# A change to a kernel

A Trainium2 kernel in raw Bass. Each change is traced through the code before it is run; then its result is given, and at the end why.

## The inputs

The reference program's inputs, by name, type and shape:

~~~text
L0_attn_x: bfloat16 [2, 1024, 256]
L0_attn_W_qkv: bfloat16 [256, 768]
L0_attn_b_qkv: bfloat16 [768]
L0_attn_W_out: bfloat16 [256, 256]
L0_attn_b_out: bfloat16 [256]
L0_ffn_router_w: float32 [16, 256]
L0_ffn_expert_bias: float32 [16]
L0_ffn_gate_proj: float32 [16, 256, 224]
L0_ffn_up_proj: float32 [16, 256, 224]
L0_ffn_down_proj: float32 [16, 224, 256]
L1_attn_Wq: float32 [256, 256]
L1_attn_Wk: float32 [256, 256]
L1_attn_Wv: float32 [256, 256]
L1_attn_Wf: float32 [32, 256]
L1_attn_bf: float32 [32]
L1_attn_Wo: float32 [256, 256]
L1_ffn_w_gate: int8 [256, 1024]
L1_ffn_w_up: int8 [256, 1024]
L1_ffn_w_down: int8 [1024, 256]
L1_ffn_s_gate: float32 [1024]
L1_ffn_s_up: float32 [1024]
L1_ffn_s_down: float32 [256]
~~~

## The kernel

This version passes the check below. Parts that the changes do not touch are left out, as marked.

~~~python
from contextlib import ExitStack
import concourse.bass as bass
from concourse import mybir
ALU = mybir.AluOpType
ACT = mybir.ActivationFunctionType
F32 = mybir.dt.float32
BF16 = mybir.dt.bfloat16
I8 = mybir.dt.int8
I32 = mybir.dt.int32
P = 128
B = 2
S = 1024
D = 256
T = B * S // P
TB = S // P
KC = D // P
EPS = 1e-5
E = 16
# ... lines 19 to 26 left out
MASKED = -1e30
class Core:
# ... lines 29 to 32 left out
    def sb(self, name, shape, dt):
        return self.ctx.enter_context(self.nc.sbuf_tensor(f"{self.tag}_{name}", shape, dt))
    def ps(self, name, shape, dt):
        return self.ctx.enter_context(self.nc.psum_tensor(f"{self.tag}_{name}", shape, dt))
    def sem(self, name):
        s = Core.semaphores.enter_context(self.nc.semaphore(f"{self.tag}_{name}"))
        Core.counted.append(s)
        return s
def clear(nc):
    with nc.Block() as block:
        @block.gpsimd
        def _(pool):
            for s in Core.counted:
# ... lines 46 to 52 stand in the diff
        block = ctx.enter_context(nc.Block())
# ... lines 54 to 61 stand in the diff
            act.dma_start(mask[:], a["mask"]).then_inc(loaded, 16)
            act.wait_ge(ident_loaded, 16)
            nc.scalar.copy(ident_b[:], ident_f[:]).then_inc(rounded, 1)
            act.wait_ge(rounded, 1)
class Norm:
# ... lines 67 to 81 left out
    def signals(self):
        self.counted, self.chain, self.std_ready, self.less_done, self.normed, self.half_set = (
            self.c.sem(n) for n in ("counted", "chain", "std_ready", "less_done", "normed", "half_set"))
# ... lines 85 to 124 left out
def normalise(nc, tag, x, xT=None, ident=None, dt=None, res=None, out=None):
    with ExitStack() as ctx:
        c = Core(nc, ctx, tag)
        added = c.sem("added")
        if res is not None:
            x_in, y, first = res
# ... lines 131 to 137 left out
        if out is not None:
            stored = c.sem("stored")
        block = ctx.enter_context(nc.Block())
        @block.gpsimd
        def _(pool):
            if res is not None:
                first.root(pool)
            if xT is not None:
                second.root(pool)
        @block.vector
        def _(dve):
            if res is not None:
# ... lines 150 to 154 left out
                for t in range(T + 1):
                    if t < T:
                        if first.rounded:
                            first.tile(dve, t, y[:, t, :], yn[:, t, :])
# ... lines 159 to 175 left out
            def _(pe):
                for g in range(T // per):
                    pe.wait_ge(second.normed, per * (g + 1))
                    if g >= 2:
                        pe.wait_ge(copied, g - 1)
                    for k in range(KC):
                        for i in range(per):
                            last = nc.tensor.transpose(turned[:, g % 2, k, i, :],
                                                       xn[:, per * g + i, k * P:(k + 1) * P], ident[:])
                    last.then_inc(turn_done, 1)
        @block.scalar
        def _(act):
            if res is not None and not first.rounded:
                for t in range(T):
                    first.tile_on_act(act, t, y[:, t, :], yn[:, t, :])
            if xT is not None:
                for g in range(T // per):
                    act.wait_ge(turn_done, g + 1)
                    nc.scalar.copy(xT[:, :, g * per * P:(g + 1) * per * P],
                                   turned[:, g % 2].rearrange("p k i n -> p k (i n)")).then_inc(copied, 1)
                act.wait_ge(copied, T // per)
        if out is not None:
            @block.sync
            def _(sp):
                o = out.rearrange("b (t p) d -> p (b t) d", p=P)
                for g in range(NG):
# ... lines 202 to 208 stand in the diff
        w_sb = c.sb("w", [P, KC, 3 * D], BF16)
        b_sb = c.sb("b", [P, 2 * KC], BF16)
        bq = c.sb("bq", [P, 2 * KC], F32)
        bv_sb = c.sb("bv", [P, D], BF16)
        qk = c.sb("qk", [P, 2 * KC, B * S], BF16)
        raw = c.sb("raw", [P, 4, 512], BF16)
# ... lines 215 to 222 stand in the diff
            sp.dma_start(w_sb[:], w.rearrange("(k p) n -> p k n", p=P)).then_inc(loaded, 16)
            sp.dma_start(b_sb[:], b[0:2 * D].rearrange("(c p) -> p c", p=P), allow_slow_non_contiguous=True).then_inc(loaded, 16)
            sp.dma_start(bv_sb[:], bv[0:1, :].broadcast_to([P, D])).then_inc(loaded, 16)
            for ch in range(2 * KC):
                rows = (q_rows if ch < KC else k_rows)
                for s in range(B):
                    sp.wait_ge(qk_ready, 4 * ch + 2 * s + 2)
                    sp.dma_start(rows[s * D + (ch % KC) * P:s * D + (ch % KC + 1) * P, :],
                                 qk[:, ch, s * S:(s + 1) * S]).then_inc(stored, 16)
            sp.wait_ge(stored, 16 * 2 * KC * B)
        @block.tensor
        def _(pe):
            pe.wait_ge(loaded, 48)
            for ch in range(2 * KC):
                for n in range(4):
                    i = 4 * ch + n
                    if i >= 4:
                        pe.wait_ge(raw_ready, i - 3)
                    for k in range(KC):
                        last = nc.tensor.matmul(acc[:, i % 4, :], w_sb[:, k, ch * P:(ch + 1) * P],
                                                xT[:, k, n * 512:(n + 1) * 512], start=(k == 0), stop=(k == KC - 1))
                    last.then_inc(acc_ready, 1)
            for t in range(T):
                if t >= 2:
                    pe.wait_ge(vraw_ready, t - 1)
                for k in range(KC):
# ... lines 249 to 254 stand in the diff
                act.wait_ge(acc_ready, i + 1)
                if i >= 4:
                    act.wait_ge(qk_ready, i - 3)
                nc.scalar.mul(raw[:, i % 4, :], acc[:, i % 4, :], 0.25 if i // 4 < KC else 1.0).then_inc(raw_ready, 1)
            for t in range(T):
                act.wait_ge(v_acc, t + 1)
                if t >= 2:
                    act.wait_ge(v_ready, t - 1)
                nc.scalar.copy(vraw[:, t % 2, :], vacc[:, t % 2, 0:D]).then_inc(vraw_ready, 1)
        @block.vector
        def _(dve):
            dve.wait_ge(loaded, 48)
            nc.vector.tensor_scalar(bq[:, 0:KC], b_sb[:, 0:KC], 0.25, None, ALU.mult).then_inc(bias_ready, 1)
            nc.vector.tensor_copy(bq[:, KC:2 * KC], b_sb[:, KC:2 * KC]).then_inc(bias_ready, 1)
            dve.wait_ge(bias_ready, 2)
            for i in range(8 * KC):
                ch = i // 4
                dve.wait_ge(raw_ready, i + 1)
                nc.vector.tensor_scalar(qk[:, ch, (i % 4) * 512:(i % 4 + 1) * 512], raw[:, i % 4, :], bq[:, ch:ch + 1],
                                        None, ALU.add).then_inc(qk_ready, 1)
            for t in range(T):
                dve.wait_ge(vraw_ready, t + 1)
# ... lines 277 to 282 left out
RING = 4
PR = 12
AHEAD = 3
HW = 32
# ... lines 287 to 291 left out
        for qb, h in ((e // 2, e % 2), (e // 2 + TB // 2, 1 - e % 2)):
# ... lines 293 to 295 left out
CHUNKS = row_chunks()
# ... lines 297 to 300 left out
def exp_steps():
    steps = []
    for half in range(2):
        for kb in range(4 * half + 4):
            q0 = max(kb, 4 * half) * P
            for h in range(2):
                steps.append((h, kb, q0, (half + 1) * 512 - q0, kb >= 4 * half))
    return steps
# ... lines 309 to 314 stand in the diff
        for h in range(2):
            out.append((qb, h, at))
            at += (qb + 1) * P
    return out, at
# ... lines 319 to 329 stand in the diff
        turned_sb = c.sb("turned_sb", [P, 4, S], BF16)
        mx = c.sb("mx", [P, 2, NI], BF16)
        total = c.sb("total", [P, 2, NI], F32)
# ... lines 333 to 337 left out
        names = ("sc_ready", "maxed", "less_max", "exp_done", "summed", "inv_ready", "p_ready", "turn_done", "pv_done", "o_free", "v_ready", "mark")
        (sc_ready, maxed, less_max, exp_done, summed, inv_ready, p_ready, turn_done, pv_done, o_free,
         v_ready, mark) = (c.sem(n) for n in names)
        copied = (c.sem("copied_even"), c.sem("copied_odd"))
        qk_loaded = (c.sem("qk_loaded0"), c.sem("qk_loaded1"))
        block = ctx.enter_context(nc.Block())
        main = units // 2 - 1
        def rounds(eng, slot):
            with eng.Fori(0, main, 1) as r:
                slot(r, 0, False)
                slot(r, 1, False)
            slot(main, 0, False)
            slot(main, 1, True)
        def after(r, j):
            return (r, 1) if j == 0 else (r + 1, 0)
        def copy_turned(eng, copy, r, j, e):
# ... lines 354 to 356 left out
            eng.wait_ge(pv_done, 2 * NI * r + n + 1)
            copy(turned_sb[:, e % 4, 0:w], turned[:, e % 2, 0:w]).then_inc(copied[e % 2], 1)
        @block.sync
        def _(sp):
            def load(r, j):
# ... lines 362 to 368 stand in the diff
                for j in range(2):
                    sp.wait_ge(sc_ready, 2 * NI * r + NI * (j + 1))
                    load(r + 1, j)
        @block.tensor
        def _(pe):
            pe.sem_inc(turn_done, 2 * NI)
            pe.sem_inc(pv_done, 4)
            def scores(r, j, e):
                qb, h, _ = ITEMS[e]
                n = NI * j + e
                if e == 0:
                    pe.wait_ge(qk_loaded[j], 64 * (r + 1))
                pe.wait_ge(maxed, 2 * NI * r + n + 1)
# ... lines 382 to 389 stand in the diff
                n = NI * j + e
                pe.wait_ge(p_ready, 2 * NI * r + n + 1)
                pe.wait_ge(copied[e % 2], NI * r + n // 2 + 1)
                for kb in range(qb + 1):
                    last = nc.tensor.transpose(turned[:, n % 2, kb * P:(kb + 1) * P],
                                               rows[:, j, at + kb * P:at + (kb + 1) * P], ident_b[:])
                last.then_inc(turn_done, 1)
            def values(r, j, e):
                qb, h, _ = ITEMS[e]
                n = NI * j + e
                if e == 0:
                    pe.wait_ge(v_ready, 2 * r + j + 1)
# ... lines 402 to 407 left out
                last.then_inc(pv_done, 1)
            for e in range(NI):
                scores(0, 0, e)
            def slot(r, j, last):
                for e in range(NI + 4):
                    if not last and e < NI:
                        scores(*after(r, j), e)
                    if 2 <= e < NI + 2:
                        turn(r, j, e - 2)
                    if e >= 4:
                        values(r, j, e - 4)
            rounds(pe, slot)
        @block.scalar
        def _(act):
            act.sem_inc(summed, 2)
            act.sem_inc(o_free, 2)
            def exp(r, j, e):
                qb, h, at = ITEMS[e]
# ... lines 426 to 428 left out
            def total_of(r, j, e):
                qb, h, at = ITEMS[e]
# ... lines 431 to 439 left out
            def slot(r, j, last):
                for e in range(NI + 2):
                    if not last and 1 <= e <= NI:
                        total_of(*after(r, j), e - 1)
                    if e - 2 in ACT_TURNED:
                        copy_turned(act, nc.scalar.copy, r, j, e - 2)
                    if not last and e < NI:
                        exp(*after(r, j), e)
                finish(r, j)
# ... lines 449 to 455 left out
        def _(pool):
            def copy_v(r, j):
                nc.gpsimd.tensor_copy(v_sb[:, j], v_units[:, 2 * r + j]).then_inc(v_ready, 1)
            copy_v(0, 0)
            def slot(r, j, last):
                if not last:
                    pool.wait_ge(pv_done, 2 * NI * r + NI * j + 4)
                    pool.sem_inc(mark)
                    copy_v(*after(r, j))
            rounds(pool, slot)
        @block.vector
        def _(dve):
# ... lines 468 to 470 left out
            def maximum(r, j, e):
                qb, h, at = ITEMS[e]
# ... lines 473 to 481 left out
            def less(r, j, e):
                qb, h, at = ITEMS[e]
# ... lines 484 to 493 left out
            def scale(r, j, e):
                qb, h, at = ITEMS[e]
# ... lines 496 to 500 left out
            def slot(r, j, last):
                for e in range(NI + 2):
# ... lines 503 to 512 left out
                        less(*after(r, j), e)
                    if e == 1:
                        inverse(r, j)
# ... lines 516 to 522 stand in the diff
        v_sb = c.sb("v", [P, RING, TB, 2, HW], dt)
        oT = c.sb("oT", [2 * HW, 2, S], F32)
        odd = c.sb("odd", [2 * HW, 2, S], F32)
        probs = c.sb("probs", [P, PR, 512], dt)
        unread = c.sb("unread", [P, SLOTS, 512], BF16)
        mx = c.sb("mx", [P, 2, 2, TB, 2], F32)
        mcol = c.sb("mcol", [P, 2, TB, 2, 64], BF16)
        row = c.ps("row", [P, SLOTS, 512], F32)
# ... lines 531 to 539 stand in the diff
        block = ctx.enter_context(nc.Block())
        main = units // RING - 1
        def rounds(eng, slot):
            with eng.Fori(0, main, 1) as g:
                for j in range(RING):
                    slot(g, j, 2)
            for j in range(RING):
                slot(main, j, min(2, RING - 1 - j))
# ... lines 548 to 550 left out
        def _(sp):
            def load(u, j):
                k_load(sp, u, k_sb[:, j], qk_loaded[j])
                q_load(sp, u, q_sb[:, j], qk_loaded[j])
            def store(u, j, g):
                sp.wait_ge(added, RING * g + j + 1)
                for h in range(2):
                    sp.dma_start(o_rows[bass.ds((u * 2 + h) * (hd + 1), hd + 1), :],
# ... lines 559 to 564 stand in the diff
                if type(g) is not int or j + 3 < RING:
                    sp.wait_ge(st_ready, NS * RING * g + NS * j + 2)
                    load(RING * g + (j + 3), (j + 3) % RING)
                store(RING * g + j, j, g)
            rounds(sp, slot)
            for k in range(2):
                sp.wait_ge(stored[k], STORED * (units // 2 + 1))
        @block.tensor
        def _(pe):
            pe.sem_inc(pv_done, PR)
            def row_chunk(g, j, i):
                qb, h, lo, w = CHUNKS[i]
                if i == 0:
                    pe.wait_ge(qk_loaded[j], 16 * loads * (g + 1))
                if i == SLOTS - 1 and (j or type(g) is not int or g):
                    pe.wait_ge(max_added, RING * g + j)
                pe.wait_ge(row_free, NC * RING * g + NC * j + i + 1)
                nc.tensor.matmul(row[:, i % SLOTS, 0:w], q_sb[:, j, qb * P:(qb + 1) * P],
                                 k_sb[:, j, h, lo:lo + w], start=True, stop=True).then_inc(row_ready, 1)
            def turn_max(g, j):
                pe.wait_ge(m_parts, 3 * RING * g + 3 * j + 3)
                pe.wait_ge(row_free, NC * RING * g + NC * (j + 1) + SLOTS)
                turned_bank = row[:, SLOTS - 1].bitcast(BF16)
                for qb in range(TB):
                    last = nc.tensor.transpose(turned_bank[:, qb * P:(qb + 1) * P],
                                               mcol[:, j % 2, qb].rearrange("p h r -> p (h r)"), ident_b[:])
                last.then_inc(turned, 1)
            def scores(g, j, s):
                h, kb, q0, w, diag = STEPS[s]
                n = NS * j + s
# ... lines 595 to 606 stand in the diff
                    pe.wait_ge(v_ready, RING * g + j + 1)
# ... lines 608 to 613 stand in the diff
                    at = HW * (2 * (kb % 2) + h)
                    last = nc.tensor.matmul(o[at:at + HW, half, q:q + w], v_sb[:, j, kb, h, :],
                                            probs[:, (NS * j + s) % PR, 0:w], start=(kb < 2), stop=(kb >= 4 * half + 2),
                                            skip_group_check=True)
                last.then_inc(pv_done, 4)
            def later(g, j, left, what):
                for i in what:
                    if i == TURN:
                        if left:
                            turn_max(*after(g, j, 1))
                    elif i >= NC // 2:
                        if left:
# ... lines 626 to 631 stand in the diff
                row_chunk(0, 1, i)
            turn_max(0, 0)
            for i in range(SLOTS - 1, NC // 2):
                row_chunk(0, 1, i)
            for s in range(AHEAD):
                scores(0, 0, s)
            def slot(g, j, left):
                for four in range(NS // 4):
                    for i in range(4):
                        s = 4 * four + i + AHEAD
                        if s < NS:
                            scores(g, j, s)
# ... lines 644 to 650 stand in the diff
            act.sem_inc(exp_done, AHEAD)
            act.sem_inc(o_free[0], 1)
            act.wait_ge(o_clear, 1)
            def copy_first(g, j):
                act.wait_ge(pv_done, NS * RING * g + NS * j + FIRST_HALF + PR)
                act.wait_ge(stored[j % 2], STORED * (RING // 2) * g + STORED * (j // 2 + 1))
                nc.scalar.copy(oT[:, j % 2, 0:512], o[0:2 * HW, 0, :])
                nc.scalar.copy(odd[:, j % 2, P:512], o[2 * HW:4 * HW, 0, P:512]).then_inc(o_free[0], 1)
            def copy_second(g, j):
                act.wait_ge(pv_done, NS * RING * g + NS * j + PR)
                nc.scalar.copy(oT[:, (j + 1) % 2, 512:S], o[0:2 * HW, 1])
                nc.scalar.copy(odd[:, (j + 1) % 2, 512:S], o[2 * HW:4 * HW, 1]).then_inc(o_free[1], 1)
            def slot(g, j, left):
                for s in range(NS):
                    h, kb, q0, w, _ = STEPS[s]
                    n = NS * j + s
                    act.wait_ge(st_ready, NS * RING * g + n + 1)
                    act.wait_ge(pv_done, NS * RING * g + NS * j + 4 * (s // 4 + 1))
                    nc.scalar.activation(probs[:, n % PR, 0:w], st[:, n % AHEAD, 0:w], ACT.Exp).then_inc(exp_done, 1)
                    if s == 3:
                        copy_second(g, j)
                    if s == 12:
                        copy_first(g, j)
# ... lines 674 to 676 left out
        def _(pool):
            def copy_v(u, j):
                nc.gpsimd.tensor_copy(v_sb[:, j % RING, :, :, 0:hd + 1], v_units[:, u]).then_inc(v_ready, 1)
            def add_odd(g, j):
                pool.wait_ge(o_free[1], RING * g + j + 2)
                pool.sem_inc(mark)
                to = oT[0:2 * HW, j % 2, P:S]
                nc.gpsimd.tensor_tensor(out=to, in0=to, in1=odd[:, j % 2, P:S], op=ALU.add).then_inc(added, 1)
# ... lines 685 to 697 stand in the diff
            nc.vector.memset(o[:, 1], 0.0).then_inc(o_clear, 1)
            nc.vector.memset(mcol[:], 0.0).then_inc(m_clear, 1)
            dve.wait_ge(m_clear, 1)
            def max_of(g, j, i):
                qb, h, lo, w = CHUNKS[i]
                at = S - (qb + 1) * P + lo
                dve.wait_ge(row_ready, NC * RING * g + NC * j + i + 1)
                dve.wait_ge(row_free, NC * RING * g + NC * j + i + 1)
                dve.sem_inc(mark)
                nc.vector.tensor_tensor_reduce(
                    out=unread[:, i % SLOTS, 0:w], in0=row[:, i % SLOTS, 0:w], in1=mask[:, at:at + w], scale=1.0,
                    scalar=-3e38, op0=ALU.add, op1=ALU.max,
                    accum_out=mx[:, j % 2, lo // 512, qb, h:h + 1]).then_inc(row_free, 1)
            def parts_of_max(g, j):
                m, top = mcol[:, j % 2], mx[:, j % 2, 0]
                n = 3 * RING * g + 3 * j
                dve.wait_ge(row_free, NC * RING * g + NC * (j + 1) + SLOTS)
# ... lines 715 to 717 left out
                nc.vector.tensor_scalar(m[:, :, :, m_row], top, -1.0, None, ALU.mult).then_inc(m_parts, 1)
                dve.wait_ge(m_parts, n + 2)
                nc.vector.scalar_tensor_tensor(out=m[:, :, :, m_row + 1], in0=top, scalar=-1.0,
                                               in1=m[:, :, :, m_row], op0=ALU.mult, op1=ALU.subtract).then_inc(m_parts, 1)
# ... lines 722 to 733 left out
            def slot(g, j, left):
# ... lines 735 to 747 left out
def project_out(nc, tag, att, w, bias, y, norm, ident):
    per = 4
    with ExitStack() as ctx:
# ... lines 751 to 754 left out
        raw_ready = c.sem("raw_ready")
# ... lines 756 to 758 left out
        loaded, turn_done, attT_ready, acc_ready, y_ready = (
            c.sem(n) for n in ("loaded", "turn_done", "attT_ready", "acc_ready", "y_ready"))
        block = ctx.enter_context(nc.Block())
        @block.sync
        def _(sp):
            sp.dma_start(w_sb[:], w.rearrange("(k p) n -> p k n", p=P)).then_inc(loaded, 16)
            sp.dma_start(b_sb[:], bias[0:1, :].broadcast_to([P, D])).then_inc(loaded, 16)
# ... lines 766 to 791 left out
        def _(act):
            for g in range(T // per):
                act.wait_ge(turn_done, g + 1)
                if g >= 2:
                    act.wait_ge(acc_ready, per * (g - 1))
                nc.scalar.copy(attT[:, g % 2], turned[:, g % 2]).then_inc(attT_ready, 1)
# ... lines 798 to 811 left out
def project_rows(nc, tag, o_rows, w, of_head, y, norm):
    hd = D // H1
    pieces = B * S // 512
    rows = o_rows.rearrange("(b k h r) n -> b k h r n", b=B, k=KC, r=hd + 1)
    with ExitStack() as ctx:
# ... lines 817 to 823 left out
        w_loaded, head_loaded, sums_loaded, inverted, spread, divided, acc_ready, y_ready = (c.sem(n) for n in (
            "w_loaded", "head_loaded", "sums_loaded", "inverted", "spread", "divided", "acc_ready", "y_ready"))
        loaded = [c.sem(f"loaded{n}") for n in range(pieces)]
        block = ctx.enter_context(nc.Block())
        def load(eng, n, k):
            b, lo = n // 2, n % 2 * 512
            eng.dma_start(o[:, n, k, :], rows[b, k, :, 0:hd, lo:lo + 512]).then_inc(loaded[n], 16)
        @block.sync
        def _(sp):
            sp.dma_start(sums[:], o_rows.rearrange("(h r) n -> h r n", r=hd + 1)[:, hd, :]).then_inc(sums_loaded, 16)
            for n in range(pieces):
                load(sp, n, 0)
        @block.scalar
        def _(act):
            act.dma_start(head_sb[:], of_head).then_inc(head_loaded, 16)
            for n in range(pieces):
                load(act, n, 1)
                if n == 0:
                    act.dma_start(w_sb[:], w.rearrange("(k p) n -> p k n", p=P)).then_inc(w_loaded, 16)
            for t in range(T):
                act.wait_ge(acc_ready, t + 1)
                nc.scalar.copy(y[:, t, :], acc[:, t % 2, 0:D]).then_inc(y_ready, 1)
        @block.vector
        def _(dve):
            dve.wait_ge(sums_loaded, 16)
            for half in range(2):
                at = slice(half * 512, (half + 1) * 512)
# ... lines 851 to 888 left out
def router(nc, xT, rw, bias, wts):
    with ExitStack() as ctx:
# ... lines 891 to 903 left out
        loaded, split_done, acc_ready, chain, ex_ready = (
            c.sem(n) for n in ("loaded", "split_done", "acc_ready", "chain", "ex_ready"))
        block = ctx.enter_context(nc.Block())
        @block.sync
        def _(sp):
            sp.dma_start(r_sb[:], rw.rearrange("(k p) e -> p k e", p=P)).then_inc(loaded, 16)
            sp.dma_start(b_sb[:], bias[0:1, :].broadcast_to([P, E])).then_inc(loaded, 16)
        @block.tensor
        def _(pe):
            pe.wait_ge(split_done, 4)
            for t in range(T):
                for n in range(3 * KC):
                    last = nc.tensor.matmul(acc[:, t, :], xT[:, n % KC, t * P:(t + 1) * P],
                                            parts[:, n // KC, n % KC, :], start=(n == 0), stop=(n == 3 * KC - 1))
            last.then_inc(acc_ready, 1)
        @block.scalar
        def _(act):
            act.wait_ge(chain, 3)
            nc.scalar.activation(ex[:], lm[:], ACT.Exp).then_inc(ex_ready, 1)
        @block.vector
        def _(dve):
            dve.wait_ge(loaded, 32)
            def step(i, ins):
# ... lines 927 to 952 left out
def experts(nc, xT, wts, gate, up, down, y, norm):
    with ExitStack() as ctx:
# ... lines 955 to 970 left out
        block = ctx.enter_context(nc.Block())
        main = E // 2 - 1
# ... lines 973 to 975 left out
        def rounds(eng, expert):
            with eng.Fori(0, main, 1) as r:
                expert(r, 0, False)
                expert(r, 1, False)
            expert(main, 0, False)
            expert(main, 1, True)
# ... lines 982 to 1000 left out
        def _(pool):
            def split(r, j, first):
# ... lines 1003 to 1008 left out
                def step(i, ins):
# ... lines 1010 to 1058 left out
        def _(act):
            def expert(r, j, last):
                for m in range(8):
                    n = 8 * j + m
                    act.wait_ge(gu_ready, 16 * r + n + 1)
                    act.wait_ge(act_ready, 16 * r + n + 1)
                    nc.scalar.activation(th[:, n % 2, :], gu[0:IC, n % 2, 0, :], ACT.Tanh, scale=0.5).then_inc(th_ready, 1)
            rounds(act, expert)
# ... lines 1067 to 1106 left out
def qkv1(nc, xT, wq, wk, wv, wf, bf, q_rows, k_rows, c_rows, v_units, k_sb):
    hd = D // H1
    with ExitStack() as ctx:
# ... lines 1110 to 1128 left out
        loaded, acc_ready, qf_ready, split_done, v_acc, v_out, f_acc, gates, f_chain, c_stored, set_ones = (c.sem(n) for n in names)
        stored = [c.sem("stored_a"), c.sem("stored_b")]
        block = ctx.enter_context(nc.Block())
# ... lines 1132 to 1203 left out
        def _(dve):
            def gate_step(i):
# ... lines 1206 to 1212 left out
                elif i == 1:
                    ins = nc.vector.tensor_tensor(out=zr[:], in0=za[:], in1=zr[:], op=ALU.add)
# ... lines 1215 to 1220 left out
                elif i == 3 + B:
                    ins = nc.vector.tensor_tensor(out=crest[:], in0=nsum[:], in1=cparts[:, 0], op=ALU.subtract)
                elif i == 4 + B:
                    ins = nc.vector.tensor_copy(cparts[:, 1], crest[:])
                else:
                    ins = nc.vector.tensor_tensor(out=cparts[:, 2], in0=crest[:], in1=cparts[:, 1], op=ALU.subtract)
                ins.then_inc(f_chain, 1)
            for n in range(16):
# ... lines 1229 to 1233 left out
                def step(i, ins):
# ... lines 1235 to 1243 left out
        def _(pool):
            nc.gpsimd.memset(ones[:], 1.0).then_inc(set_ones, 1)
            nc.gpsimd.memset(v_units[:, :, :, :, hd:hd + 1], 1.0).then_inc(set_ones, 1)
            nc.gpsimd.memset(k_sb[:], 0.0).then_inc(set_ones, 1)
            pool.wait_ge(set_ones, 3)
def int8_mlp(nc, xT, wg, wu, wdn, sg, su, sd, y, norm):
    with ExitStack() as ctx:
# ... lines 1251 to 1270 left out
        block = ctx.enter_context(nc.Block())
        @block.sync
        def _(sp):
            sp.dma_start(raw[:, 0], wg.rearrange("(k p) n -> p k n", p=P)).then_inc(g_loaded, 16)
            sp.dma_start(raw[:, 1], wu.rearrange("(k p) n -> p k n", p=P)).then_inc(u_loaded, 16)
            sp.dma_start(rawd[:], wdn.rearrange("(k p) n -> p k n", p=P)).then_inc(d_loaded, 16)
            sp.dma_start(s_sb[:, 0], sg.rearrange("(c p) -> p c", p=P), allow_slow_non_contiguous=True).then_inc(s_loaded, 16)
            sp.dma_start(s_sb[:, 1], su.rearrange("(c p) -> p c", p=P), allow_slow_non_contiguous=True).then_inc(s_loaded, 16)
            sp.dma_start(sd_sb[:], sd[0:1, :].broadcast_to([P, D])).then_inc(s_loaded, 16)
# ... lines 1280 to 1331 left out
        def _(pool):
            pool.wait_ge(d_loaded, 16)
            nc.gpsimd.tensor_copy(wd_sb[:], rawd[:].bitcast(I8)).then_inc(wd_ready, 1)
# ... lines 1335 to 1352 left out
        def _(dve):
# ... lines 1354 to 1383 left out
            for g in range(NG):
                for i in range(GT):
# ... lines 1386 to 1390 left out
                    nc.vector.tensor_tensor(out=y[:, n, :], in0=dn[:, n % 4, 0:D], in1=sd_sb[:], op=ALU.mult).then_inc(y_ready, 1)
                    if n:
                        dve.wait_ge(y_ready, n)
# ... lines 1394 to 1400 stand in the diff
          for n, r in (("q1_rows", B * D), ("k1_rows", B * D), ("c1_rows", B * H1))}
    data = 6 * hd
    with ExitStack() as ctx:
        c1 = Core(nc, ctx, "l1")
        v_units = c1.sb("v_units", [P, units, TB, 2, hd + 1], F32)
        k_sb = c1.sb("k", [P, RING, 2, S], BF16)
        o_rows = nc.dram_tensor("o1_rows", (B * H1 * (hd + 1), S), F32, kind="Internal").ap()
        with ExitStack() as s:
            xT = Core(nc, s, "l1").sb("xT", [P, KC, B * S], F32)
# ... lines 1410 to 1413 left out
        def part_rows(sp, u, of_head, src, sem, at, first, count, repeat=False):
            planes = src.rearrange("(a r) n -> a r n", a=3)
            for h in range(2):
                rows = planes[first:first + (1 if repeat else count), bass.ds(u * (2 * hd) + h * hd, hd), :]
                if repeat:
                    rows = rows.broadcast_to([count, hd, S])
                sp.dma_start(of_head(h)[64 * h + hd * at:64 * h + hd * (at + count), :], rows).then_inc(sem, 16)
        def q_load(sp, u, q, sem):
            part_rows(sp, u, lambda h: q, dr["q1_rows"], sem, 0, 0, 3, True)
# ... lines 1423 to 1429 stand in the diff
            part_rows(sp, u, lambda h: k[:, h], dr["k1_rows"], sem, 5, 0, 1)
            for h in range(2):
# ... lines 1432 to 1438 stand in the diff
        c = Core(nc, ctx, "all")
        x_sb = c.sb("x", [P, T, D], BF16)
        y = c.sb("y", [P, T, D], F32)
# ... lines 1442 to 1453 stand in the diff
            hd, heads = 16, 16
            units = B * heads // 2
# ... lines 1456 to 1466 stand in the diff
        clear(nc)
        norm = Norm(nc, Core(nc, ctx, "res"), False)
        with ExitStack() as layer:
# ... lines 1470 to 1476 stand in the diff
            clear(nc)
            norm.signals()
            int8_mlp(nc, xT, a["w_gate"], a["w_up"], a["w_down"], a["s_gate"], a["s_up"], a["s_down"], y, norm)
            normalise(nc, "r3", xf, res=(xf, y, norm), out=out)
        clear(nc)
def kernel(**inputs):
    import numpy as _np
# ... lines 1484 to 1489 left out
    arrays = {
        "x": i["L0_attn_x"], "w_qkv": i["L0_attn_W_qkv"], "b_qkv": i["L0_attn_b_qkv"],
        "b_v": i["L0_attn_b_qkv"][2 * D:].reshape(1, D), "w_out": i["L0_attn_W_out"],
        "b_out": i["L0_attn_b_out"].reshape(1, D),
        "router_w": i["L0_ffn_router_w"].T, "expert_bias": i["L0_ffn_expert_bias"].reshape(1, E),
        "gate": i["L0_ffn_gate_proj"], "up": i["L0_ffn_up_proj"], "down": i["L0_ffn_down_proj"],
        "wq": i["L1_attn_Wq"].T, "wk": i["L1_attn_Wk"].T, "wv": i["L1_attn_Wv"].T, "wf": i["L1_attn_Wf"].T,
        "wo": i["L1_attn_Wo"].T, "bf": i["L1_attn_bf"].reshape(H1, 1),
        "w_gate": i["L1_ffn_w_gate"].view(_np.int32), "w_up": i["L1_ffn_w_up"].view(_np.int32),
        "w_down": i["L1_ffn_w_down"].view(_np.int32),
# ... lines 1500 to 1510 stand in the diff
        v = _np.ascontiguousarray(v)
        feed[f"in_{name}"] = v
        aps[name] = nc.dram_tensor(f"in_{name}", v.shape, _mybir.dt.from_np(v.dtype), kind="ExternalInput").ap()
# ... lines 1514 to 1517 left out
~~~

## The check

Each version is built for the chip and then run in the instruction-level simulator with its race detector on. The run must end, and the outputs must be finite and agree with the reference within bounds. A version can fail by a data race, a semaphore race, a deadlock, NaN or inf, wrong values, a read of memory that it has not written, or a refusal by the build. The simulator fills memory that was never written with NaN and refuses most reads of bytes that still belong to an earlier tile. The race detector takes semaphore waits and drains, with what follows from them, as order. Queue order serves between TensorE's matmuls and transposes, except in the row-tile case below; on another engine it does not order a compute instruction's write after an earlier compute instruction's read, whatever the distance. It also counts as data races, when nothing orders them, two engines on one PSUM bank and 32-partition quadrant, reads included; two matmuls from different row tiles of one tiling mode into one bank and quadrant; and two Pool instructions in which different Q7 cores both read or both write the same 16 partitions, the cores being counted from each operand's start partition. A wait on an engine's compute instruction covers its earlier compute instructions. Most reads of SBUF or PSUM bytes last written under another tensor's name are refused, padding included.

## Change 1, to the kernel above

~~~diff
--- before.py
+++ after.py
@@ -46,7 +46,7 @@
                 pool.sem_clear(s)
     Core.counted.clear()
     Core.semaphores.close()
-def load_stage(nc, x_sb, ident_f, ident_b, mask, late, a):
+def load_stage(nc, x_sb, ident_f, ident_b, mask, a):
     with ExitStack() as ctx:
         c = Core(nc, ctx, "load")
         ident_loaded, loaded, rounded = (c.sem(n) for n in ("ident_loaded", "loaded", "rounded"))
@@ -54,8 +54,7 @@
         @block.sync
         def _(sp):
             sp.dma_start(x_sb[:], a["x"].rearrange("b (t p) d -> p (b t) d", p=P)).then_inc(loaded, 16)
-            sp.dma_start(late[:], a["late"]).then_inc(loaded, 16)
-            sp.wait_ge(loaded, 48)
+            sp.wait_ge(loaded, 32)
         @block.scalar
         def _(act):
             act.dma_start(ident_f[:], a["identity"]).then_inc(ident_loaded, 16)
@@ -202,7 +201,7 @@
                     sp.wait_ge(added, GT * (g + 1))
                     sp.dma_start(o[:, GT * g:GT * (g + 1), :], x[:, GT * g:GT * (g + 1), :]).then_inc(stored, 16)
                 sp.wait_ge(stored, 16 * NG)
-def qkv0(nc, xT, w, b, bv, q_rows, k_rows, v_units):
+def qkv0(nc, xT, w, b, bv, q_rows, k_rows, v_units, q_heads, k_heads):
     hd, heads = 16, 16
     with ExitStack() as ctx:
         c = Core(nc, ctx, "qkv0")
@@ -215,8 +214,8 @@
         vraw = c.sb("vraw", [P, 2, D], BF16)
         acc = c.ps("acc", [P, 4, 512], F32)
         vacc = c.ps("vacc", [P, 2, 512], F32)
-        names = ("loaded", "bias_ready", "acc_ready", "raw_ready", "qk_ready", "v_acc", "vraw_ready", "v_ready", "stored")
-        loaded, bias_ready, acc_ready, raw_ready, qk_ready, v_acc, vraw_ready, v_ready, stored = (c.sem(n) for n in names)
+        names = ("loaded", "bias_ready", "acc_ready", "raw_ready", "qk_ready", "v_acc", "vraw_ready", "v_ready", "stored", "rows_clear")
+        loaded, bias_ready, acc_ready, raw_ready, qk_ready, v_acc, vraw_ready, v_ready, stored, rows_clear = (c.sem(n) for n in names)
         block = ctx.enter_context(nc.Block())
         @block.sync
         def _(sp):
@@ -249,6 +248,11 @@
                     last = nc.tensor.matmul(vacc[:, t % 2, 0:D], xT[:, k, t * P:(t + 1) * P],
                                             w_sb[:, k, 2 * D:3 * D], start=(k == 0), stop=(k == KC - 1))
                 last.then_inc(v_acc, 1)
+        @block.gpsimd
+        def _(pool):
+            nc.gpsimd.memset(q_heads[:], 0.0).then_inc(rows_clear, 1)
+            nc.gpsimd.memset(k_heads[:], 0.0).then_inc(rows_clear, 1)
+            pool.wait_ge(rows_clear, 2)
         @block.scalar
         def _(act):
             for i in range(8 * KC):
@@ -309,6 +313,17 @@
 STEPS = exp_steps()
 NS = len(STEPS)
 FIRST_HALF = 8
+MASK_PAIRS = tuple(s for s in range(0, NS, 2) if STEPS[s][4])
+MASKS = len(MASK_PAIRS)
+def stairs():
+    out = []
+    for blk in range(TB):
+        edges = (0, 32, 64, 96) if blk < 6 else (0, 43, 86)
+        out += [(blk * P + lo, blk * P + hi, (blk + 1) * P) for lo, hi in zip(edges, edges[1:])]
+    return out
+STAIRS = len(stairs())
+def masks_by(step):
+    return sum(s < step for s in MASK_PAIRS)
 def items():
     out, at = [], 0
     for qb in range(TB):
@@ -319,11 +334,9 @@
 ITEMS, COLS = items()
 NI = len(ITEMS)
 ACT_TURNED = (1, 3, 5, 7, 9, 11)
-def rounded_attention(nc, units, hd, q_rows, k_rows, v_units, att, mask, ident_b):
+def rounded_attention(nc, units, hd, q_rows, k_rows, q_sb, k_sb, v_units, att, mask, ident_b):
     with ExitStack() as ctx:
         c = Core(nc, ctx, "a0")
-        q_sb = c.sb("q", [P, 2, S], BF16)
-        k_sb = c.sb("k", [P, 2, S], BF16)
         v_sb = c.sb("v", [P, 2, TB, 2 * hd], BF16)
         rows = c.sb("rows", [P, 2, COLS], BF16)
         unread = c.sb("unread", [P, 2, S], BF16)
@@ -362,7 +375,7 @@
                 for h in range(2):
                     at = (2 * r + j) * (2 * hd) + h * hd
                     sp.dma_start(q_sb[32 * h:32 * h + hd, j], q_rows[bass.ds(at, hd), :]).then_inc(qk_loaded[j], 16)
-                    sp.dma_start(k_sb[32 * h:32 * h + hd, j], k_rows[bass.ds(at, hd), :]).then_inc(qk_loaded[j], 16)
+                    sp.dma_start(k_sb[32 * h:32 * h + hd, j, h], k_rows[bass.ds(at, hd), :]).then_inc(qk_loaded[j], 16)
             load(0, 0)
             load(0, 1)
             with sp.Fori(0, main, 1) as r:
@@ -382,8 +395,8 @@
                 for lo in range(0, (qb + 1) * P, 512):
                     w = min(512, (qb + 1) * P - lo)
                     last = nc.tensor.matmul(sc[:, n % 2, lo // 512, 0:w],
-                                            q_sb[32 * h:32 * h + hd, j, qb * P:(qb + 1) * P],
-                                            k_sb[32 * h:32 * h + hd, j, lo:lo + w], start=True, stop=True)
+                                            q_sb[:, j, qb * P:(qb + 1) * P],
+                                            k_sb[:, j, h, lo:lo + w], start=True, stop=True)
                 last.then_inc(sc_ready, 1)
             def turn(r, j, e):
                 qb, h, at = ITEMS[e]
@@ -516,7 +529,7 @@
                         scale(r, j, 0)
                         scale(r, j, 1)
             rounds(dve, slot)
-def attention(nc, tag, units, hd, m_row, dt, q_load, k_load, loads, k_sb, v_units, o_rows, mask, late, ident_b):
+def attention(nc, tag, units, hd, m_row, dt, q_load, k_load, k_steps, loads, k_sb, v_units, o_rows, mask, ident_b):
     with ExitStack() as ctx:
         c = Core(nc, ctx, tag)
         q_sb = c.sb("q", [P, RING, S], BF16)
@@ -531,9 +544,9 @@
         st = c.ps("st", [P, AHEAD, 512], F32)
         o = c.ps("o", [4 * HW, 2, 512], F32)
         names = ("row_ready", "row_free", "turned", "max_added", "m_parts", "m_clear", "st_ready", "exp_done",
-                 "pv_done", "v_ready", "o_clear", "added", "v_clear", "mark")
+                 "pv_done", "v_ready", "o_clear", "added", "v_clear", "masked", "stairs_loaded", "mark")
         (row_ready, row_free, turned, max_added, m_parts, m_clear, st_ready, exp_done, pv_done, v_ready,
-         o_clear, added, v_clear, mark) = (c.sem(n) for n in names)
+         o_clear, added, v_clear, masked, stairs_loaded, mark) = (c.sem(n) for n in names)
         o_free = [c.sem("o_free_first"), c.sem("o_free_second")]
         stored = [c.sem("stored_a"), c.sem("stored_b")]
         qk_loaded = [c.sem(f"qk_loaded{j}") for j in range(RING)]
@@ -559,6 +572,7 @@
                                  oT[HW * h:HW * h + hd + 1, j % 2]).then_inc(stored[j % 2], 16)
             for k in range(2):
                 sp.sem_inc(stored[k], STORED)
+            k_steps(sp, k_sb, stairs_loaded)
             for j in range(3):
                 load(j, j)
             def slot(g, j, left):
@@ -595,12 +609,8 @@
                 if s == 0:
                     pe.wait_ge(max_added, RING * g + j + 1)
                 pe.wait_ge(exp_done, NS * RING * g + n + 1)
-                last = nc.tensor.matmul(st[:, n % AHEAD, 0:w], k_sb[:, j, h, kb * P:(kb + 1) * P],
-                                        q_sb[:, j, q0:q0 + w], start=True, stop=True)
-                if diag:
-                    last = nc.tensor.matmul(st[:, n % AHEAD, 0:P], ident_b[:], late[:], start=False, stop=True,
-                                            skip_group_check=True)
-                last.then_inc(st_ready, 1)
+                nc.tensor.matmul(st[:, n % AHEAD, 0:w], k_sb[:, j, h, kb * P:(kb + 1) * P],
+                                 q_sb[:, j, q0:q0 + w], start=True, stop=True).then_inc(st_ready, 1)
             def values(g, j, four):
                 half = STEPS[4 * four][2] // 512
                 if four == 0:
@@ -608,6 +618,8 @@
                 if four == half * FIRST_HALF // 4:
                     pe.wait_ge(o_free[half], RING * g + j + 1)
                 pe.wait_ge(exp_done, NS * RING * g + NS * j + 4 * (four + 1) + AHEAD)
+                if STEPS[4 * four][4]:
+                    pe.wait_ge(masked, MASKS * RING * g + MASKS * j + masks_by(4 * (four + 1)))
                 for s in range(4 * four, 4 * (four + 1)):
                     h, kb, q0, w, diag = STEPS[s]
                     q = q0 - 512 * half
@@ -626,6 +638,7 @@
                             row_chunk(*after(g, j, 1), i)
                     elif left > 1:
                         row_chunk(*after(g, j, 2), i)
+            pe.wait_ge(stairs_loaded, 32)
             for i in range(NC):
                 row_chunk(0, 0, i)
             for i in range(SLOTS - 1):
@@ -644,7 +657,9 @@
                         elif left:
                             scores(*after(g, j, 1), s - NS)
                         later(g, j, left, LATER[four][i])
-                    values(g, j, four)
+                        if i == 1 and four:
+                            values(g, j, four - 1)
+                values(g, j, NS // 4 - 1)
             rounds(pe, slot)
         @block.scalar
         def _(act):
@@ -685,13 +700,34 @@
             nc.gpsimd.memset(v_sb[:], 0.0).then_inc(v_clear, 1)
             pool.wait_ge(v_clear, 1)
             copy_v(0, 0)
-            def slot(g, j, left):
+            def causal(g, j, s):
+                n = NS * j + s
+                pool.wait_ge(exp_done, NS * RING * g + n + 2 + AHEAD)
+                pool.sem_inc(mark)
+                first = probs[:, n % PR:n % PR + 2, 0:P]
+                nc.gpsimd.affine_select(first, first, [[0, 2], [1, P]], ALU.is_ge, 0.0, base=0,
+                                        channel_multiplier=-1).then_inc(masked, 1)
+            def slot(g, j, left, before):
                 if left:
                     pool.wait_ge(pv_done, NS * RING * g + NS * j + PR)
                     pool.sem_inc(mark)
                     copy_v(RING * g + j + 1, j + 1)
-                add_odd(g, j)
-            rounds(pool, slot)
+                for s in MASK_PAIRS[:MASKS // 2]:
+                    causal(g, j, s)
+                if before is not None:
+                    add_odd(*before)
+                for s in MASK_PAIRS[MASKS // 2:]:
+                    causal(g, j, s)
+            def previous(g, j):
+                return (g, j - 1) if j else (g - 1, RING - 1)
+            for j in range(RING):
+                slot(0, j, 2, previous(0, j) if j else None)
+            with pool.Fori(1, main, 1) as g:
+                for j in range(RING):
+                    slot(g, j, 2, previous(g, j))
+            for j in range(RING):
+                slot(main, j, min(2, RING - 1 - j), previous(main, j))
+            add_odd(main, RING - 1)
         @block.vector
         def _(dve):
             dve.sem_inc(row_free, SLOTS)
@@ -1394,7 +1430,7 @@
                         norm.count(n - 1, y)
             dve.wait_ge(y_ready, T)
             norm.count(T - 1, y)
-def forget_attention(nc, a, x1, xf, y, norm, ident_f, ident_b, mask, late):
+def forget_attention(nc, a, x1, xf, y, norm, ident_f, ident_b, mask):
     hd = D // H1
     units = B * H1 // 2
     dr = {n: nc.dram_tensor(n, (3 * r, S), BF16, kind="Internal").ap()
@@ -1423,7 +1459,7 @@
             part_rows(sp, u, lambda h: q, dr["q1_rows"], sem, 3, 1, 2, True)
             part_rows(sp, u, lambda h: q, dr["q1_rows"], sem, 5, 2, 1)
             for h in range(2):
-                sp.dma_start(q[64 * h + data:64 * (h + 1), :], a["q_tail"]).then_inc(sem, 16)
+                sp.dma_start(q[64 * h + data:64 * (h + 1), :], a["q_tail"][h]).then_inc(sem, 16)
         def k_load(sp, u, k, sem):
             part_rows(sp, u, lambda h: k[:, h], dr["k1_rows"], sem, 0, 0, 3)
             part_rows(sp, u, lambda h: k[:, h], dr["k1_rows"], sem, 3, 0, 2)
@@ -1432,7 +1468,11 @@
                 sp.dma_start(k[64 * h + data:64 * h + data + 3, h, :],
                              dr["c1_rows"].rearrange("(a r) n -> a r n", a=3)[:, bass.ds(u * 2 + h, 1), :]).then_inc(sem, 16)
                 sp.dma_start(k[64 * h + data + 3:64 * h + data + 5, h, :], a["one_rows"]).then_inc(sem, 16)
-        attention(nc, "a1", units, hd, data + 3, F32, q_load, k_load, 18, k_sb, v_units, o_rows, mask, late, ident_b)
+        def k_steps(sp, k, sem):
+            for h in range(2):
+                sp.dma_start(k[64 * h + data + 5:64 * (h + 1)].rearrange("r j p n -> r (j p) n"),
+                             a["k_stairs"][h].unsqueeze(1).broadcast_to([STAIRS // 2, 2 * RING, S])).then_inc(sem, 16)
+        attention(nc, "a1", units, hd, data + 3, F32, q_load, k_load, k_steps, 18, k_sb, v_units, o_rows, mask, ident_b)
         project_rows(nc, "o1", o_rows, a["wo"], a["of_head"], y, norm)
 def program(nc, a, out):
     with ExitStack() as ctx:
@@ -1442,12 +1482,11 @@
         ident_f = c.sb("ident_f", [P, P], F32)
         ident_b = c.sb("ident_b", [P, P], BF16)
         mask = c.sb("mask", [P, S], F32)
-        late = c.sb("late", [P, P], BF16)
         xf = c.sb("xf", [P, T, D], F32)
         xT_bf = c.sb("xT_bf", [P, KC, B * S], BF16)
         q0_rows = nc.dram_tensor("q0_rows", (B * D, S), BF16, kind="Internal").ap()
         k0_rows = nc.dram_tensor("k0_rows", (B * D, S), BF16, kind="Internal").ap()
-        load_stage(nc, x_sb, ident_f, ident_b, mask, late, a)
+        load_stage(nc, x_sb, ident_f, ident_b, mask, a)
         with ExitStack() as layer:
             c0 = Core(nc, layer, "l0")
             x1 = x_sb
@@ -1456,11 +1495,13 @@
             v_units = c0.sb("v_units", [P, units, TB, 2 * hd], BF16)
             y0 = c0.sb("y0", [P, T, D], BF16)
             att = c0.sb("att", [P, TB, B * D], BF16)
+            q_heads = c0.sb("q_heads", [P, 2, S], BF16)
+            k_heads = c0.sb("k_heads", [P, 2, 2, S], BF16)
             with ExitStack() as s:
                 xT = Core(nc, s, "l0").sb("xT", [P, KC, B * S], BF16)
                 normalise(nc, "n0", x_sb, xT, ident_b, BF16)
-                qkv0(nc, xT, a["w_qkv"], a["b_qkv"], a["b_v"], q0_rows, k0_rows, v_units)
-            rounded_attention(nc, units, hd, q0_rows, k0_rows, v_units, att, mask, ident_b)
+                qkv0(nc, xT, a["w_qkv"], a["b_qkv"], a["b_v"], q0_rows, k0_rows, v_units, q_heads, k_heads)
+            rounded_attention(nc, units, hd, q0_rows, k0_rows, q_heads, k_heads, v_units, att, mask, ident_b)
             norm = Norm(nc, Core(nc, layer, "n1r"), True)
             project_out(nc, "o0", att, a["w_out"], a["b_out"], y0, norm, ident_b)
             normalise(nc, "n1", x1, xT_bf, ident_b, BF16, res=(x_sb, y0, norm))
@@ -1470,7 +1511,7 @@
             wts = Core(nc, layer, "m0").sb("wts", [P, T, E], F32)
             router(nc, xT_bf, a["router_w"], a["expert_bias"], wts)
             experts(nc, xT_bf, wts, a["gate"], a["up"], a["down"], y, norm)
-        forget_attention(nc, a, x1, xf, y, norm, ident_f, ident_b, mask, late)
+        forget_attention(nc, a, x1, xf, y, norm, ident_f, ident_b, mask)
         with ExitStack() as layer:
             xT = Core(nc, layer, "m1").sb("xT", [P, KC, B * S], F32)
             normalise(nc, "n3", xf, xT, ident_f, F32, res=(xf, y, norm))
@@ -1500,11 +1541,14 @@
         "s_gate": i["L1_ffn_s_gate"], "s_up": i["L1_ffn_s_up"], "s_down": i["L1_ffn_s_down"].reshape(1, D),
         "identity": _np.eye(P, dtype=_np.float32),
         "mask": _np.where(_np.arange(S)[None, :] - (S - P) > _np.arange(P)[:, None], _np.float32(MASKED), _np.float32(0)),
-        "late": _np.where(_np.arange(P)[None, :] < _np.arange(P)[:, None], MASKED, 0.0).astype(bf16),
         "of_head": (_np.arange(B * H1)[:, None, None, None] == _np.arange(B)[None, :, None, None] * H1
                     + (_np.arange(KC)[:, None] * P + _np.arange(P)[None, :])[None, None] // (D // H1)).astype(_np.float32),
         "one_rows": _np.ones((2, S), dtype=bf16),
-        "q_tail": _np.repeat((_np.arange(16) < 3).astype(bf16)[:, None], S, axis=1),
+        "q_tail": _np.concatenate([_np.repeat((_np.arange(5) < 3).astype(bf16)[None, :, None], 2, axis=0).repeat(S, axis=2),
+                                   _np.array([[lo <= n < hi for n in range(S)] for lo, hi, _ in stairs()]
+                                             ).astype(bf16).reshape(2, STAIRS // 2, S)], axis=1),
+        "k_stairs": _np.array([[MASKED if hi <= n < end else 0.0 for n in range(S)] for _, hi, end in stairs()]
+                              ).astype(bf16).reshape(2, STAIRS // 2, S),
     }
     feed, aps = {}, {}
     for name, v in arrays.items():
~~~

### Trace

**1. Hunks in order.**
- load_stage: `late` and its DMA go; `loaded` wait 48 becomes 32.
- qkv0: takes `q_heads`, `k_heads`; Pool memsets both, `rows_clear`.
- Constants: `MASK_PAIRS`, `MASKS`, `stairs()`, `STAIRS`, `masks_by`.
- rounded_attention: q/k come from outside; k gets a head plane; score matmuls contract 128 rows.
- attention: `k_steps`, `masked`, `stairs_loaded`; the `late` matmul goes; `values` is issued later.
- Pool: `causal` masks `probs`; `add_odd` moves one slot later.
- forget_attention: `q_tail[h]`, `k_steps`. program and kernel: allocations and host arrays.

**2. load_stage.** Increments on `loaded` are x (16) and mask (16), since ident_f uses `ident_loaded`. 32 is exact. The only printed reader of `late` was the removed matmul.

**3. Layer 0 operands.** Who fills the rows outside the heads? `memset(q_heads[:], 0.0)` and `memset(k_heads[:], 0.0)` write all 128 partitions under the same names, and Pool waits for 2 before the qkv0 block ends. The loads follow in a later block. They write q rows 0-15 and 32-47 of slot j, and k rows 0-15 in plane 0, 32-47 in plane 1. For h=0, q rows 32-47 meet zeros in k plane 0, so the product is head 0 alone. Four DMAs of 16 give the 64 that PE waits for. Reload waits `sc_ready` NI*(j+1), after the last read of slot j. Both memsets start at partition 0, so each Q7 core keeps its own partitions. The operands no longer form distinct row tiles.

**4. Space.** q_heads 4 KiB plus k_heads 8 KiB live through the layer, against 8 KiB before in the attention only; `late` returns 256 bytes. Visible tensors in rounded_attention (rows 36 KiB, turned_sb 8, about 53 common, about 36 in the layer) stay far under 208 KiB. The experts' total cannot be formed, but it does not grow: q_heads and k_heads go with layer 0.

**5. Stairs shapes.** Blocks 0-5 give 3 each, blocks 6-7 give 2 each: 18+4 = 22, half is 11. Six times hd plus 16 tail rows must be 64, so hd=8 and data=48. Rows 53-63 and 117-127 are 11 each. q_tail is (2,5,S) joined with (2,11,S), so 16 rows. k_stairs is (2,11,S), in the same order. The destination view [11,8,1024] matches broadcast [11,8,S]; j and p merge because they are adjacent.

**6. Does each head see all 22 stairs?** `k[64*h+data+5:64*(h+1)]` covers all slots and both planes, and q holds both halves, so yes. Later k loads write rows up to 52 of a half (48-50 c rows, 51-52 ones) and leave the stairs. The max rows are 51 and 52; q_tail is zero there. The addition of the max itself is left out, but `mcol` is zero elsewhere by its memset.

**7. Stair values.** Query in [lo,hi) times key in [hi,end) gives about -1e30; such keys are always later than the query. No permitted pair is touched. In max_of the mask adds another -1e30, finite in fp32.

**8. Order of the stairs.** The zeroing of k_sb ended with `set_ones` 3 in an earlier block. Two DMAs give 32; PE waits `stairs_loaded` 32 before the first row_chunk. PE is the only printed reader of k_sb in this stage.

**9. Within a stair.** Later keys inside the same 32 to 43 columns reach Exp unmasked. Can it overflow? The forget bias grows with the distance, at most 42 steps here; fp32 Exp needs about 88, or two per step. Ordinary gates of about 0.7 to 0.8 give some 35. The inputs are not printed, so this remains a data risk. A finite value is replaced, not multiplied.

**10. affine_select.** st has keys on partitions and queries on columns, and for a diagonal step q0=kb*128. The expression column minus partition, is_ge 0, keeps query>=key. Pattern [2],[128] matches `probs[:, n%12:n%12+2, 0:P]`; n is even, so the slots end by 12. SBUF fp32 on Pool touches no PSUM.

**11. Mask counts.** NS=24: steps 0-7 and 16-23 are diagonal. Pairs are 0,2,4,6,16,18,20,22, MASKS=8. masks_by gives 2, 4, 6, 8 for four=0,1,4,5. Groups 2 and 3 need none. `exp_done` starts at 3, so n+2+AHEAD covers both steps of the pair.

**12. Reuse of probs.** Exp 12 writes slot 0 after pv_done 16, which is init 12 plus values(0); values(0) waited for masked 2. Exp 16 (slot 4) needs values(1), which waited for masked 4. Pool's second mask of slot 4 follows exp 16-17, so Pool's own earlier access is also ordered by semaphores.

**13. Does delayed `values` deadlock?** values(0) is issued after scores(8), which needs exp 5. Exp 12 needs values(0); copy_first after exp 12 needs values(1), issued after scores(12), which needs exp 9. Exp 20 needs values(2), issued after scores(16), exp 13. Next unit's exp 4 needs values(4), after scores 24, exp 21. values(5) comes after scores of the next unit's step 2, which need only exp 23. Copy_second at the next s==3 needs values(5), already unblocked. No cycle.

**14. Pool order.** Slot j: wait pv_done 24j+12, requiring masks of unit j-1, already issued. Masks 0-6 need exp 7. add_odd(j-1) needs o_free[1] >= j+1, given at ACT s==3. Masks 16-22 need exp 17 onwards, whose values(1) had masked 4. First unit has no previous; in the loop, g=1,j=0 uses (0,3): wait 5. Middle g=3,j=2 uses (3,1): wait 15. Final add_odd(7,3) waits 33, the same last count the earlier code required.

**15. SP behind add_odd.** store(j) waits until Pool slot j+1; only then load(j+4) goes out, first used in PE slot j+2. PE slot j+1 uses unit j+3 at most, already loaded. copy_first(j) needs store j-2, whose add_odd ran in Pool slot j-1. Does oT or odd get overwritten early? That same stored wait covers unit j-2's add, and copy_second(j) follows copy_first(j-1), which waited for unit j-3.

**16. PSUM.** st keeps `exp_done` n+1 before slot n%3. o banks keep o_free. `start=True, stop=True` with the increment on the sole matmul is complete.

**17. Weighing.** No certain fault appears. The riskiest new access is Pool's in-place write of `probs`, closed by `pe.wait_ge(masked, ...)` before values and pv_done before exp. Residual risks are Exp range within a stair, and builder handling of `g - 1` or the broadcast. A pass is expected.

Verdict before the run: it passes the check (chance of passing: 80 in 100).

### Result

The version passed the check. It also gave the right result on a Trainium2 chip.

## Why change 1 passed

A near version produced NaN or inf:

~~~text
NonfiniteError: dt.float32@a1_st_set:[[1536, 128], [1, 384]]_acted has 623 nonfinite elements, 1.2674967447916665%
~~~

From that version to this one (the hunks that bear on the fault; 2 others are left out):

~~~diff
--- before.py
+++ after.py
@@ -316,4 +316,11 @@
 MASK_PAIRS = tuple(s for s in range(0, NS, 2) if STEPS[s][4])
 MASKS = len(MASK_PAIRS)
+def stairs():
+    out = []
+    for blk in range(TB):
+        edges = (0, 32, 64, 96) if blk < 6 else (0, 43, 86)
+        out += [(blk * P + lo, blk * P + hi, (blk + 1) * P) for lo, hi in zip(edges, edges[1:])]
+    return out
+STAIRS = len(stairs())
 def masks_by(step):
     return sum(s < step for s in MASK_PAIRS)
@@ -566,4 +573,5 @@
             for k in range(2):
                 sp.sem_inc(stored[k], STORED)
+            k_steps(sp, k_sb, stairs_loaded)
             for j in range(3):
                 load(j, j)
@@ -631,4 +639,5 @@
                     elif left > 1:
                         row_chunk(*after(g, j, 2), i)
+            pe.wait_ge(stairs_loaded, 32)
             for i in range(NC):
                 row_chunk(0, 0, i)
@@ -1451,5 +1460,5 @@
             part_rows(sp, u, lambda h: q, dr["q1_rows"], sem, 5, 2, 1)
             for h in range(2):
-                sp.dma_start(q[64 * h + data:64 * (h + 1), :], a["q_tail"]).then_inc(sem, 16)
+                sp.dma_start(q[64 * h + data:64 * (h + 1), :], a["q_tail"][h]).then_inc(sem, 16)
         def k_load(sp, u, k, sem):
             part_rows(sp, u, lambda h: k[:, h], dr["k1_rows"], sem, 0, 0, 3)
@@ -1460,5 +1469,9 @@
                              dr["c1_rows"].rearrange("(a r) n -> a r n", a=3)[:, bass.ds(u * 2 + h, 1), :]).then_inc(sem, 16)
                 sp.dma_start(k[64 * h + data + 3:64 * h + data + 5, h, :], a["one_rows"]).then_inc(sem, 16)
-        attention(nc, "a1", units, hd, data + 3, F32, q_load, k_load, 18, k_sb, v_units, o_rows, mask, ident_b)
+        def k_steps(sp, k, sem):
+            for h in range(2):
+                sp.dma_start(k[64 * h + data + 5:64 * (h + 1)].rearrange("r j p n -> r (j p) n"),
+                             a["k_stairs"][h].unsqueeze(1).broadcast_to([STAIRS // 2, 2 * RING, S])).then_inc(sem, 16)
+        attention(nc, "a1", units, hd, data + 3, F32, q_load, k_load, k_steps, 18, k_sb, v_units, o_rows, mask, ident_b)
         project_rows(nc, "o1", o_rows, a["wo"], a["of_head"], y, norm)
 def program(nc, a, out):
@@ -1532,5 +1545,9 @@
                     + (_np.arange(KC)[:, None] * P + _np.arange(P)[None, :])[None, None] // (D // H1)).astype(_np.float32),
         "one_rows": _np.ones((2, S), dtype=bf16),
-        "q_tail": _np.repeat((_np.arange(16) < 3).astype(bf16)[:, None], S, axis=1),
+        "q_tail": _np.concatenate([_np.repeat((_np.arange(5) < 3).astype(bf16)[None, :, None], 2, axis=0).repeat(S, axis=2),
+                                   _np.array([[lo <= n < hi for n in range(S)] for lo, hi, _ in stairs()]
+                                             ).astype(bf16).reshape(2, STAIRS // 2, S)], axis=1),
+        "k_stairs": _np.array([[MASKED if hi <= n < end else 0.0 for n in range(S)] for _, hi, end in stairs()]
+                              ).astype(bf16).reshape(2, STAIRS // 2, S),
     }
     feed, aps = {}, {}
~~~

The weak place is the exponential of keys later than the query. Exp runs on `st` before `affine_select` zeroes those entries, and the maximum comes from rows where `mask` hides later keys, so it does not bound them. They can lie up to 127 positions ahead inside a diagonal block.

`k_stairs` against the matching `q_tail` rows adds about -1e30 from the next edge to the block's end. This leaves at most 31 positions in blocks 0 to 5 and 42 in blocks 6 and 7. `k_steps` fills both head planes of every slot, and `pe.wait_ge(stairs_loaded, 32)` precedes the first read.

The near version has `masked` and its Pool select, but no stairs. Its message names `a1_st_set` with `_acted`, the Exp result: 623 of 128 × 384 = 49152 elements, 1.2675%. The width 384 fits a diagonal step with kb 1 or 5; which one is not named. The likely source is forget bias accumulated over the longer distance.

The deciding rule comes from the message: a nonfinite activation result is refused there, even if a later select would replace it. That fp32 exp overflows near 88 is arithmetic. That the remaining 42 positions stay below it is shown by the run, since the inputs are not printed.

The trace in hindsight. The forecast was right. Step 9 decided it: it asked whether "Later keys inside the same 32 to 43 columns" could overflow, and found at most 42 steps of distance. Its closing rested on a guess, "Ordinary gates of about 0.7 to 0.8", which the pass settles for these inputs only. Steps 5 to 8 carry the stairs' shape, coverage and order, and recount correctly: 22 rows, 11 per half, 8 planes, 32 on the semaphore. Step 17 ranked Pool's write of `probs` as riskiest and left the Exp range as residual, so the main risk was seen but not placed first. Step 6 rested on a left-out line for adding the maximum. The doubts about `g - 1` and the broadcast are settled by the pass.

To carry over. When a mask moves from before an exponential to after it, bound every masked-out input of the exponential too, since a maximum taken over allowed entries does not, and the simulator refuses the inf before the select can discard it.
